# A change to a kernel

A Trainium2 kernel in raw Bass. Each change is traced through the code before it is run; then its result is given, and at the end why.

## The inputs

The reference program's inputs, by name, type and shape:

~~~text
L0_attn_x: float32 [16, 512, 128]
L0_attn_W_in: float32 [128, 512]
L0_attn_W_xp: float32 [256, 129]
L0_attn_W_B: float32 [64, 256]
L0_attn_W_C: float32 [64, 256]
L0_attn_W_out: float32 [256, 128]
L0_attn_D: float32 [256]
L0_attn_A_log: float32 []
L0_ffn_Wg: float32 [8, 128]
L0_ffn_ln_scale: float32 [8, 128]
L0_ffn_ln_bias: float32 [8, 128]
L0_ffn_W1: float32 [8, 128, 32]
L0_ffn_b1: float32 [8, 32]
L0_ffn_W2: float32 [8, 32, 128]
L0_ffn_b2: float32 [8, 128]
L1_attn_Wq: float32 [1024, 128]
L1_attn_Wk: float32 [1024, 128]
L1_attn_Wv: float32 [128, 128]
L1_attn_Wdl: float32 [192, 128]
L1_attn_Wdt: float32 [16, 128]
L1_attn_Wout: float32 [128, 128]
L1_attn_A_log: float32 [16]
L1_attn_dt_bias: float32 [16]
L1_attn_Lp: float32 [16, 12]
L1_attn_ln_g: float32 [128]
L1_attn_ln_b: float32 [128]
L1_ffn_wf: float32 [128, 128]
L1_ffn_uf: float32 [128, 128]
L1_ffn_bf: float32 [128]
L1_ffn_wi: float32 [128, 128]
L1_ffn_ui: float32 [128, 128]
L1_ffn_bi: float32 [128]
L1_ffn_wc: float32 [128, 128]
L1_ffn_uc: float32 [128, 128]
L1_ffn_bc: float32 [128]
L1_ffn_wo: float32 [128, 128]
L1_ffn_uo: float32 [128, 128]
L1_ffn_bo: float32 [128]
L1_ffn_in_c: float32 [128]
~~~

## The kernel

This version passes the check below. Parts that the changes do not touch are left out, as marked.

~~~python
import numpy as np
B, T, D = 16, 512, 128
TILES = T // 128
INNER, STATE = 256, 64
E, HID = 8, 32
H, HS, HD = 16, 64, 8
LEVELS = 10
CHUNK = 32
NODES = 32
EPS = 1e-5
BIG = 1e30
def _weight_columns():
# ... lines 13 to 32 left out
def build(nc, x, weights, consts, out):
# ... lines 34 to 40 left out
    with ExitStack() as ctx:
# ... lines 42 to 118 left out
        alpha = sb("alpha", 256)
# ... lines 120 to 143 left out
        POOL_ADDS = 9
# ... lines 145 to 154 left out
        names = """ident_loaded front_loaded products_loaded consts_loaded heads_loaded loaded folded setup_ps setup_ev bias_ready G_ps G_ready Gh_ready Gl_ready gates_xh_ready gates_xl_ready
# ... lines 156 to 162 left out
            lev_abs e4_ready alpha_steps vp_ready r_ps r_copied m_ps m_copied
# ... lines 164 to 167 left out
            cp_ps cp_ready end_loaded0 end_loaded1 end_loaded2 end_sum end_tanh end_add end_pool_add end_stored""".split()
        R = {n: sem(n) for n in names}
        def later(i, n=0):
            return not (isinstance(i, int) and i == 0 and n == 0)
# ... lines 172 to 182 left out
                stages(i, i + 1)
            last()
        @block.sync
        def _(sp):
            def first():
                load_x(0)
                heads, rest, front = wat["Wq"][0], cat["sel6"][0], wat["Wvdw"][0]
                sp.dma_start(K[:, 0:rest], consts[:, 0:rest]).then_inc(R["ident_loaded"], 16)
                sp.dma_start(W[:, 0:front], weights[:, 0:front]).then_inc(R["front_loaded"], 16)
                sp.dma_start(gx[:, 0:heads - kept], weights[:, kept:heads]).then_inc(R["products_loaded"], 16)
                sp.dma_start(K[:, rest:cwidth], consts[:, rest:cwidth]).then_inc(R["consts_loaded"], 16)
                sp.dma_start(gx[:, heads - kept:wwidth - kept], weights[:, heads:wwidth]).then_inc(R["heads_loaded"], 16)
                sp.dma_start(W[:, front:kept], weights[:, front:kept]).then_inc(R["loaded"], 16)
            def load_x(j):
                if later(j):
                    sp.wait_ge(R["x1_ready"], j)
                src = x[j:j + 1] if isinstance(j, int) else x[bass.ds(j, 1)]
                sp.dma_start(view(xin[:, :], "p (a k d) -> p a k d", a=1, d=D),
                             view(src, "a (k p) d -> p a k d", p=128)).then_inc(R["x_loaded"], 16)
            def row(dram, b):
                return view(dram[b:b + 1] if isinstance(b, int) else dram[bass.ds(b, 1)], "a p n -> p (a n)")
            def store_hx(i):
                sp.wait_ge(R["vdw_ready"], 4 * i + 4)
                sp.dma_start(view(row(hx_dram, i), "p (k d) -> p k d", d=D),
                             view(vdw[:, :], "p (k c) -> p k c", k=TILES)[:, :, 144:272]).then_inc(R["hx_stored"], 16)
            def store_res(i):
                sp.wait_ge(R["res_ready"], i + 1)
                sp.dma_start(row(res_dram, i), res[:, :]).then_inc(R["res_stored"], 16)
            def load(group, hx, rs):
                for b in range(*hx):
                    sp.dma_start(end_hx[b], row(hx_dram, b)).then_inc(R[f"end_loaded{group}"], 16)
                for b in range(*rs):
                    sp.dma_start(end_res[b], row(res_dram, b)).then_inc(R[f"end_loaded{group}"], 16)
            def stages(i, j):
                if j is not None:
                    load_x(j)
                if later(i):
                    store_res(i - 1)
                store_hx(i)
            def store(b, end_view, src):
                sp.dma_start(view(out[b], "(k p) d -> p k d", p=128)[:, end_view], view(src, "p (k d) -> p k d", d=D)[:, end_view])\
                    .then_inc(R["end_stored"], 16)
            def last():
                sp.wait_ge(R["res_stored"], 16 * (B - 2))
                sp.wait_ge(R["hx_stored"], 16 * (B - 1))
                sp.wait_ge(R["x1_ready"], B)
                sp.wait_ge(R["u1_ps"], B)
                load(0, (0, 9), (0, 9))
                sp.wait_ge(R["cp_ps"], 1)
                load(1, (13, 15), (0, 0))
# ... lines 233 to 238 stand in the diff
                whole = slice(0, TILES)
                for b in range(POOL_ADDS):
                    sp.wait_ge(R["end_pool_add"], b + 1)
                    store(b, whole, end_hx[b])
                for b in range(POOL_ADDS, B - 1):
                    sp.wait_ge(R["end_add"], b + 1 - POOL_ADDS)
                    store(b, whole, end_hx[b])
                for half in range(2):
                    sp.wait_ge(R["end_add"], B - POOL_ADDS + 1 + half)
                    store(B - 1, slice(2 * half, 2 * half + 2), end_hx[B - 1])
                sp.wait_ge(R["end_stored"], 16 * (B + 1))
            schedule(sp, first, stages, last)
        @block.tensor
        def _(pe):
            def delta_weights():
                pe.wait_ge(R["front_loaded"], 16)
                pe.wait_ge(R["products_loaded"], 16)
                for q in range(2):
                    mm = pe.matmul(P1[1][:, 0:128], w("WinT", 128 * q, 128 * q + 128),
                                   spread(w("wdelta", q, q + 1), [128, 128]), start=(q == 0), stop=(q == 1))
                mm.then_inc(R["setup_ps"], 1)
            def expert_bias():
                for e in range(E):
                    mm = pe.matmul(P1[0][32 * (e % 4):32 * (e % 4) + 32, e // 4:e // 4 + 1],
                                   w("W1", HID * e, HID * e + HID), w("lnb", e, e + 1), start=True, stop=True)
                pe.wait_ge(R["consts_loaded"], 16)
                rows, at, width = k("ident", 0, 32, 32), cat["expert"][0], E * HID + 3
                for c in range(4):
                    to = slice(32 * c, 32 * c + 32)
                    pe.matmul(P1[0][to, 2:2 + width], rows, K[0:32, at:at + width], start=True, stop=True)
                    mm = pe.matmul(P1[0][to, 2 + width:2 + width + D], rows, w("b2", rows=32), start=True, stop=True)
                mm.then_inc(R["setup_ps"], 1)
            def inner_products():
                for n in range(2):
                    rows = slice(64 * n, 64 * n + 64)
                    for q in range(2):
                        mm = pe.matmul(P1[3 + n][:, 256 * q:256 * q + 256],
                                       w("WxpT", 128 * q, 128 * q + 128)[rows, :], w("WBC")[rows, :],
                                       start=True, stop=True)
                mm.then_inc(R["setup_ps"], 1)
            def scan_weights():
                pe.wait_ge(R["setup_ev"], 4)
                for n in range(2):
                    for q in range(2):
                        mm = pe.matmul(P1[2 - n][:, 0:256], w("WinT", 128 * q, 128 * q + 128),
                                       tile(y, n, 512)[:, 256 * q:256 * q + 256], start=(q == 0), stop=(q == 1))
                    mm.then_inc(R["setup_ps"], 1)
            def fold_heads(order, m):
                bank = (0, 1, 3, 4)[order % 4]
                if order < 4:
                    pe.wait_ge(R["heads_loaded"], 16)
# ... lines 290 to 458 left out
            def left_halves(i):
                pe.wait_ge(R["vp_ready"], i + 1)
                low, high, at = slice(0, 64), slice(64, 128), (0, 512, 896, 1280)
                pe.wait_ge(R["gx_copied"], 16 * i + 15)
                for n in range(TILES):
                    if n == 2:
                        pe.wait_ge(R["gx_copied"], 16 * i + 16)
                    low_mm = pe.matmul(P1[(3, 0)[n // 2]][:, 256 * (n % 2):256 * (n % 2) + 256], tile(xn1, n)[low, :],
                                       vp[low, at[n]:at[n] + 256], start=True, stop=True)
                    high_mm = pe.matmul(tile(P1[4], n), tile(xn1, n)[high, :], vp[high, at[n]:at[n] + 128],
                                        start=True, stop=True)
                    if n % 2 == 1:
                        low_mm.then_inc(R["r_ps"], 1)
                high_mm.then_inc(R["r_ps"], 1)
                pe.wait_ge(R["r_copied"], 4 * i + 1)
                for a, n in enumerate((0, 2)):
                    pe.matmul(tile(P1[3], a), tile(xn1, n), vp[:, at[n] + 256:at[n] + 384], start=True, stop=True)
                pe.matmul(tile(P1[3], 2), tile(xn1, 0), vp[:, 384:512], start=True, stop=False)
                pe.matmul(tile(P1[3], 2), tile(xn1, 1), vp[:, at[1] + 256:at[1] + 384], start=False, stop=True)\
                    .then_inc(R["r_ps"], 1)
# ... lines 479 to 577 left out
            def stages(i, j):
# ... lines 579 to 606 left out
                if i is not None:
                    pair_scores(i, 0)
                    left_halves(i)
# ... lines 610 to 664 left out
            def last():
# ... lines 666 to 677 left out
                left_halves(i)
# ... lines 679 to 693 left out
        def _(act):
# ... lines 695 to 834 left out
                if later(i):
                    act.wait_ge(R["hx_stored"], 16 * i)
                for n in range(TILES):
                    act.wait_ge(R["vdw_ps"], 4 * i + n + 1)
                    act.activation(tile(vdw, n, VDW), P1[(2 + n) % 5][:, 0:VDW], ACT.Copy)\
                        .then_inc(R["vdw_ready"], 1)
            def heads(i, a, b):
                for h in range(a, b):
                    if h == 0:
                        if later(i):
                            act.wait_ge(R["s_ps"], 4 * i)
                    act.wait_ge(R["gx_ps"], 16 * i + h + 1)
                    act.activation(tile(gx, h, T), head_bank(h)[:, :], ACT.Copy).then_inc(R["gx_copied"], 1)
            def gate_logs(i):
                act.wait_ge(R["dt_in"], i + 1)
                act.activation(dts[:, 64:128], dts[:, 0:64], ACT.Abs).then_inc(R["dt_act"], 1)
                act.wait_ge(R["dt_act"], 3 * i + 1)
                act.activation(dts[:, 128:192], dts[:, 64:128], ACT.Exp, scale=-1.0).then_inc(R["dt_act"], 1)
                act.wait_ge(R["dt_act"], 3 * i + 2)
                act.activation(dts[:, 192:256], dts[:, 128:192], ACT.Ln, bias=1.0).then_inc(R["dt_act"], 1)
            def lam_logs(i):
                if later(i):
                    act.wait_ge(R["nodes_ready"], i)
                if later(i):
                    act.wait_ge(R["alpha_steps"], i)
                act.wait_ge(R["vdw_ready"], 4 * i + 4)
                act.activation(view(lam[:, :], "p (k c) -> p k c", k=TILES),
                               view(vdw[:, :], "p (k c) -> p k c", k=TILES)[:, :, 272:432], ACT.Abs)\
                    .then_inc(R["lam_steps"], 1)
                act.wait_ge(R["lam_steps"], 3 * i + 1)
                act.activation(lam[:, :], lam[:, :], ACT.Exp, scale=-1.0).then_inc(R["lam_steps"], 1)
                act.wait_ge(R["lam_steps"], 3 * i + 2)
                act.activation(lam[:, :], lam[:, :], ACT.Ln, bias=1.0).then_inc(R["lam_steps"], 1)
            def own_values(i):
                if later(i):
                    act.wait_ge(R["y1_ps"], 4 * i)
                else:
                    act.wait_ge(R["vbd_zero"], 1)
                for c in range(4):
                    p = slice(32 * c, 32 * c + 32)
                    cp = act.activation(view(vbd[p, :], "p (n g c v) -> p n g c v", n=TILES, g=4, c=4)[:, :, :, c],
                                        view(view(vdw[p, :], "p (n c) -> p n c", n=TILES)[:, :, 0:128],
                                             "p n (g v) -> p n g v", g=4), ACT.Copy)
                cp.then_inc(R["vbd_ready"], 1)
            def level_distance(i):
                act.wait_ge(R["cgc_ps"], i + 1)
                act.activation(lev[:, :], P1[2][:, 64:320], ACT.Abs).then_inc(R["lev_abs"], 1)
            def level_decay(i):
                act.wait_ge(R["lev_abs"], i + 1)
                if later(i):
                    act.wait_ge(R["vp_ready"], i)
# ... lines 886 to 897 stand in the diff
                if a == 0 and later(i):
                    act.wait_ge(R["m_ps"], 4 * i)
                    act.wait_ge(R["ob_ready"], i)
                    act.wait_ge(R["c_ready"], B if isinstance(i, int) else i)
                for n in range(a, b):
                    cols = 384 if n == 3 else 512
                    act.wait_ge(R["r_ps"], 4 * i + n + 1)
                    act.activation(rs[:, 512 * n:512 * n + cols], P1[(3, 0, 4, 3)[n]][:, 0:cols], ACT.Copy)\
                        .then_inc(R["r_copied"], 1)
            def node_matrices(i):
                act.wait_ge(R["nodesT_ready"], i + 1)
                for g in range(4):
                    act.wait_ge(R["m_ps"], 4 * i + g + 1)
                    src = view(P1[(4, 3)[g % 2]][:, 0:480], "p (a n e) -> p a n e", a=4, e=HD)
                    dst = view(ms[:, 0:1920], "p (n g a e) -> p g a n e", g=4, a=4, e=HD)[:, g]
                    for a in range(4):
                        cp = act.activation(dst[:, a], src[:, a], ACT.Copy)
                    cp.then_inc(R["m_copied"], 1)
            def project_out(i):
                act.wait_ge(R["ytT_ps"], i + 1)
                act.activation(ytT[:, :], P1[1][:, :], ACT.Copy).then_inc(R["ytT_ready"], 1)
            def recurrence(i, n):
                ps, done = (("f_ps", "tf_ready"), ("i_ps", "ti_ready"), ("g_ps", "tg_ready"))[n]
                act.wait_ge(R[ps], i + 1)
                act.activation((tf, ti, tg)[n][:, :], P0[n][:, :], ACT.Tanh, bias=w("gate_b", n, n + 1),
                               scale=(0.5, 0.5, 1.0)[n]).then_inc(R[done], 1)
            def end_tanh(b):
                act.wait_ge(R["end_sum"], b + 1)
                if b >= POOL_ADDS + 3:
                    act.wait_ge(R["end_add"], b - 2 - POOL_ADDS)
                act.activation(end_hx[b] if b < POOL_ADDS else P0[b % 3][:, :], end_hx[b], ACT.Tanh).then_inc(R["end_tanh"], 1)
            def stages(i, j):
                if i is not None:
                    values(i)
                if i is not None and j is not None:
                    rstd0(j)
                if i is not None:
                    heads(i, 0, 2)
                    gate_logs(i)
                    heads(i, 2, 4)
                if j is not None:
                    turned_n(j)
                if i is not None:
                    heads(i, 4, 5)
                if j is not None:
                    turned_h(j)
                if i is not None:
                    heads(i, 5, 6)
                    lam_logs(i)
                if i is not None:
                    heads(i, 6, 8)
                if j is not None:
                    delta(j)
                if i is not None:
                    heads(i, 8, 10)
                    level_distance(i)
                    heads(i, 10, 11)
                    level_decay(i)
                    heads(i, 11, 12)
                if j is not None:
                    xi_copy(j)
                if i is not None:
                    heads(i, 12, 14)
# ... lines 961 to 973 stand in the diff
                if j is not None:
                    gate_tanh(j, 0)
                    gate_tanh(j, 1)
                    gate_gelu(j, 0)
                    gate_gelu(j, 1)
                    logs()
                if j is not None:
                    rstd(j, mv1[:, :], sm1, "mv1_ready", "ln1_ready", "r1_ready")
                    if i is not None:
                        gelus()
                        recurrence(i, 0)
                        recurrence(i, 1)
                    turned1(j)
                    chunk_order(j)
                    high_part(j)
                    if i is not None:
                        recurrence(i, 2)
                        logs()
                if i is not None:
                    project_out(i)
            def last():
                i = B - 1
                values(i)
                gate_logs(i)
                lam_logs(i)
                rstd2(i - 1)
                heads(i, 0, 4)
                exps()
                recurrence(i, 0)
                recurrence(i, 1)
                heads(i, 4, 6)
                recurrence(i, 2)
                heads(i, 6, 8)
                level_distance(i)
# ... lines 1008 to 1017 stand in the diff
                    end_tanh(b)
                project_out(i)
                logs()
                rstd2(i)
            schedule(act, first, stages, last)
        @block.vector
        def _(dve):
            steps = [0]
            def step(ins):
                steps[0] += 1
                ins.then_inc(R["folded"], 1)
                dve.wait_ge(R["folded"], steps[0])
            def expert_weights():
                step(dve.tensor_scalar(hide[:, :], k("alpha_mask", 0, 1), -1e4, None, ALU.mult))
                step(dve.tensor_scalar(neg_ident[:, :], ident, -1.0, None, ALU.mult))
                for end in (k("sel6"), k("sel7")):
                    step(dve.tensor_tensor(end, end, ident, ALU.subtract))
                dve.wait_ge(R["setup_ps"], 2)
                step(dve.tensor_copy(th[:, 512:512 + E * HID + 3 + D], P1[0][:, 2:2 + E * HID + 3 + D]))
                dve.tensor_tensor(bias_u[:, :], P1[0][:, 0:2], w("b1"), ALU.add).then_inc(R["bias_ready"], 1)
                step(dve.tensor_tensor(view(expert_b[:, :], "p (c x) -> p c x", c=4),
                                       spread(th[:, 512:512 + E * HID].unsqueeze(1), [128, 4, E * HID]),
                                       spread(k("own_chunk").unsqueeze(2), [128, 4, E * HID]), ALU.mult))
                w1 = view(w("W1"), "p (e h) -> p e h", e=E)
                step(dve.tensor_tensor(w1, w1, spread(w("lns").unsqueeze(2), [128, E, HID]), ALU.mult))
                step(dve.tensor_scalar(w("Wout0"), w("Wout0"), 0.5, None, ALU.mult))
            def expert_sums():
                at = 512 + E * HID
                b2_part, b2 = th[:, at:at + 3], th[:, at + 3:at + 3 + D]
                first_part, part, rest, total = b2_b[:, 0:128], th[:, 0:128], th[:, 128:256], th[:, 256:384]
                step(dve.memset(total, 0.0))
                for n in range(3):
                    step(dve.tensor_copy(first_part, b2 if n == 0 else rest))
                    step(dve.tensor_copy(part, first_part))
                    if n < 2:
                        step(dve.tensor_tensor(rest, b2 if n == 0 else rest, part, ALU.subtract))
                    step(dve.scalar_tensor_tensor(total, part, b2_part[:, n:n + 1], total, ALU.mult, ALU.add))
                step(dve.tensor_tensor(view(b2_b[:, :], "p (c d) -> p c d", c=4), spread(total.unsqueeze(1), [128, 4, D]),
                                       spread(k("own_chunk").unsqueeze(2), [128, 4, D]), ALU.mult))
            def later_weights():
                step(dve.tensor_tensor_scan(upto[:, :], spread(ones[:, 0:1], [128, 128]), ident, 0.0, ALU.mult, ALU.add))
                dve.wait_ge(R["loaded"], 16)
                dl = w("Wvdw", 128, 288)
                step(dve.tensor_tensor(dl, dl, w("Lp"), ALU.mult))
                by_level = view(dl, "p (h l) -> p h l", l=LEVELS)
                step(dve.tensor_copy(view(th[:, 0:64], "p (l h) -> p h l", h=H), by_level[:, :, 6:10]))
                step(dve.tensor_copy(view(th[:, 64:160], "p (h l) -> p h l", l=6), by_level[:, :, 0:6]))
                step(dve.tensor_copy(w("Wvdw", 128, 272), w("Wvdw", 288, 432)))
                step(dve.tensor_copy(w("Wvdw", 272, 432), th[:, 0:160]))
                step(dve.tensor_scalar(w("gates_c"), w("gates_c"), 0.5, None, ALU.mult))
# ... lines 1068 to 1097 left out
            def first():
# ... lines 1099 to 1111 left out
                scans(0)
# ... lines 1113 to 1200 left out
            def scans(j):
                dve.wait_ge(R["decay0_ready"], j + 1)
                for q in range(2):
                    dve.wait_ge(R[f"bx{q}_ready"], j + 1)
                    dve.tensor_tensor_scan(tile(y, q, T), decay0[:, :], tile(y, q, T), 0.0, ALU.mult, ALU.add)\
                        .then_inc(R[f"h{q}_ready"], 1)
# ... lines 1207 to 1287 left out
                dve.wait_ge(R["lamx_ready"], i + 1)
                if later(i):
                    dve.wait_ge(R["lev_ps"], 4 * i)
                l = low_levels()
                own = view(lam_own[:, :], "p (m l) -> p m l", l=6)
                nd = view(nodes[:, :], "p (k h n) -> p k h n", k=TILES, n=NODES)
                at = 0
                for level in range(5, 0, -1):
                    count = CHUNK >> level
                    dve.tensor_tensor(nd[:, :, :, at:at + count], spread(l[:, :, :, level:level + 1], [128, TILES, H, count]),
                                      spread(member[:, at:at + count].unsqueeze(1).unsqueeze(1), [128, TILES, H, count]), ALU.mult)
                    at += count
                dve.tensor_copy(view(nodes[:, :], "p (m n) -> p m n", n=NODES)[:, :, at:at + 1], own[:, :, 5:6])\
                    .then_inc(R["nodes_ready"], 1)
            def node_rows(i):
                dve.wait_ge(R["nodes_ready"], i + 1)
                if later(i):
                    dve.wait_ge(R["lam_ps"], 2 * i)
                dve.transpose(nodesT[:, :], nodes[:, :]).then_inc(R["nodesT_ready"], 1)
            def token_sums(i):
                dve.wait_ge(R["cgT_ps"], i + 1)
                if later(i):
                    dve.wait_ge(R["diff_ready"], 4 * i)
                dve.tensor_copy(cgt[:, :], P1[2][:, 0:64]).then_inc(R["cgt_ready"], 1)
            def level_weights(i):
                high = view(view(lam[:, :], "p (k c) -> p k c", k=TILES)[:, :, 0:64], "p k (l h) -> p l k h", h=H)
                rows = lambda ap, n: view(ap, "p (l k h) -> p l k h", l=n, k=TILES)
                dve.wait_ge(R["lam_ready"], i + 1)
                dve.wait_ge(R["e4_ready"], i + 1)
                for n, at in enumerate((0, 128)):
                    dve.scalar_tensor_tensor(rows(tile(alpha, n, 64), 1)[:, 0], rows(e4[:, at:at + 64], 1)[:, 0],
                                             k("alpha_mask", TILES * n, TILES * n + 1), high[:, n], ALU.mult, ALU.mult)
                for n in (2, 3):
                    last = dve.tensor_tensor(rows(tile(alpha, n, 64), 1)[:, 0], rows(e4[:, 64 * n + 64:64 * n + 128], 1)[:, 0],
                                             high[:, n], ALU.mult)
                last.then_inc(R["alpha_steps"], 1)
            def token_rows(i):
                dve.wait_ge(R["cgt_ready"], i + 1)
                if later(i):
                    dve.wait_ge(R["y1_ps"], 4 * i)
                dve.transpose(view(pair[:, :], "p (m t) -> p m t", t=CHUNK), spread(cgt[:, :].unsqueeze(2), [128, 64, CHUNK]))\
                    .then_inc(R["cgrow_ready"], 1)
            def pair_lams(i, n):
                dve.wait_ge(R["decay_ready"], 4 * i + n + 1)
                dve.wait_ge(R["lam_ps"], 2 * i + n // 2 + 1)
                dve.tensor_tensor(tile(pair, n, 512), tile(pair, n, 512), P1[(2, 0)[n % 2]][:, :], ALU.mult)\
                    .then_inc(R["dlam_ready"], 1)
            def pair_weights(i, n):
                dve.wait_ge(R["s_ps"], 4 * i + n + 1)
                dve.wait_ge(R["dlam_ready"], 4 * i + n + 1)
                dve.tensor_tensor(tile(pair, n, 512), tile(pair, n, 512), P1[1][:, :], ALU.mult)\
# ... lines 1339 to 1344 stand in the diff
                    o = view(lv[:, 128 * at:128 * (at + count)], "p (l h e) -> p l h e", l=count, e=HD)
                    p = view(P1[0][:, 128 * at:128 * (at + count)], "p (l h e) -> p l h e", l=count, e=HD)
                    last = dve.tensor_tensor(o, p, spread(al[:, level:level + count].unsqueeze(3), [128, count, H, HD]),
                                             ALU.mult)
                last.then_inc(R["lev_ready"], 1)
                dve.wait_ge(R["lev_ready"], 4 * i + n + 1)
                count = sum(r[2] for r in runs)
                dve.tensor_reduce(lvs[:, :], view(lv[:, 0:128 * count], "p (l v) -> p v l", l=count), AX.X, ALU.add)\
                    .then_inc(R["levsum_ready"], 1)
            def own_heads(i, n):
                dve.wait_ge(R["y1_ps"], 4 * i + n + 1)
                if later(i, n // 2):
                    dve.wait_ge(R["y2_ps"], 4 * i + n - 1)
                dve.tensor_tensor(view(tile(ym, n % 2, 512), "p (m a e) -> p m a e", m=16, a=4),
                                  view(P1[3][:, :], "p (m a e) -> p m a e", m=16, a=4),
                                  spread(k("own_head").unsqueeze(1).unsqueeze(3), [128, 16, 4, HD]), ALU.mult)\
                    .then_inc(R["ym_ready"], 1)
            def tile_sum(i, n):
                dve.wait_ge(R["y2_ps"], 4 * i + n + 1)
                dve.wait_ge(R["levsum_ready"], 4 * i + n + 1)
                if n == 0:
                    if later(i):
                        dve.wait_ge(R["ytT_ps"], i)
                dve.tensor_tensor(tile(yt, n), lvs[:, :], P1[4][:, 0:128], ALU.add).then_inc(R["yt_ready"], 1)
            def attention_out(i):
                dve.wait_ge(R["wo_ps"], i + 1)
                dve.wait_ge(R["skip_ready"], i + 1)
                dve.tensor_tensor(ob[:, :], P1[1][:, :], skip[:, :], ALU.add).then_inc(R["ob_ready"], 1)
            def stats2(i):
                dve.wait_ge(R["ob_ready"], i + 1)
                stats(ob, st2, mv2, "st2_ready", "mv2_ready", i)
            def norm2(i):
                dve.wait_ge(R["r2_ready"], i + 1)
                normalise(skip, ob, mv2, sm2[:, 4:8]).then_inc(R["n_ready"], 1)
            def recurrence(i):
                dve.wait_ge(R["tf_ready"], i + 1)
                if later(i):
                    dve.wait_ge(R["c_ready"], i)
                dve.scalar_tensor_tensor(tf[:, :], tf[:, :], 1.0, cell[:, :], ALU.add, ALU.mult)
                dve.wait_ge(R["tg_ready"], i + 1)
                dve.wait_ge(R["ti_ready"], i + 1)
                dve.scalar_tensor_tensor(ti[:, :], ti[:, :], 1.0, tg[:, :], ALU.add, ALU.mult).then_inc(R["ig_ready"], 1)
                dve.wait_ge(R["ig_ready"], i + 1)
                dve.wait_ge(R["g_ps"], i + 1)
                dve.scalar_tensor_tensor(cell[:, :], tf[:, :], 0.5, ti[:, :], ALU.mult, ALU.add).then_inc(R["c_ready"], 1)
            def cell_out():
                dve.wait_ge(R["cp_ps"], 1)
                dve.tensor_tensor(view(c_out[:, :], "p (k d) -> p k d", d=D), view(P0[0][:, :], "p (k d) -> p k d", d=D),
                                  spread(w("bo").unsqueeze(1), [128, TILES, D]), ALU.add).then_inc(R["cp_ready"], 1)
            def end_add(b):
                dve.wait_ge(R["end_tanh"], b + 1)
                if b == POOL_ADDS:
                    dve.wait_ge(R["end_loaded2"], 16 * 5)
                if b == B - 2:
                    dve.wait_ge(R["res_ready"], B - 1)
                if b == B - 1:
                    dve.wait_ge(R["res_init"], B)
                dve.tensor_tensor(end_hx[b], P0[b % 3][:, :], end_res[b], ALU.add).then_inc(R["end_add"], 1)
            def stages(i, j):
                if j is not None:
                    norm0(j)
                if i is not None:
                    gate_inputs(i)
                if j is not None:
                    second_norm0(j)
                if i is not None:
                    gates1(i)
                    if later(i):
                        attention_out(i - 1)
                    token_sums(i)
                    token_rows(i)
                if j is not None:
                    turn_logits(j)
                if i is not None:
                    lam_sum(i)
                    fold_own(i)
# ... lines 1421 to 1445 stand in the diff
                    if later(i):
                        norm2(i - 1)
                    level_sum(i, 0)
                    tile_sum(i, 0)
                if j is not None:
                    gate0(j, 0)
                if i is not None:
                    own_heads(i, 1)
                    pair_weights(i, 2)
                    level_sum(i, 1)
                    tile_sum(i, 1)
                if j is not None:
                    gate0(j, 1)
                if i is not None:
                    own_heads(i, 2)
                    level_sum(i, 2)
                    pair_weights(i, 3)
                    tile_sum(i, 2)
                    level_sum(i, 3)
                if j is not None:
                    sum0(j)
                    norm1(j)
                if i is not None:
                    own_heads(i, 3)
                    tile_sum(i, 3)
                if j is not None:
                    low_part(j)
                if i is not None and j is not None:
                    recurrence(i)
            def last_attention_out():
                dve.wait_ge(R["wo_ps"], B)
                dve.wait_ge(R["res_ready"], B - 1)
                dve.tensor_tensor(ob[:, :], P1[1][:, :], xn1[:, :], ALU.add).then_inc(R["ob_ready"], 1)
            def last_norm():
                dve.wait_ge(R["mv2_ready"], B)
                for n in range(TILES):
                    last = dve.scalar_tensor_tensor(tile(skip, n), tile(ob, n), mv2[:, 2 * n:2 * n + 1], w("lng"),
                                                    ALU.subtract, ALU.mult)
                last.then_inc(R["n_ready"], 1)
                dve.wait_ge(R["r2_ready"], B)
                dve.wait_ge(R["n_ready"], B)
                dve.wait_ge(R["end_add"], B - POOL_ADDS)
                for n in range(TILES):
                    done = dve.scalar_tensor_tensor(tile(end_hx[B - 1], n), tile(skip, n), sm2[:, 4 + n:5 + n],
                                                    tile(end_hx[B - 1], n), ALU.mult, ALU.add)
                    if n % 2 == 1:
                        done.then_inc(R["end_add"], 1)
            def last():
                i = B - 1
                attention_out(i - 1)
                gate_inputs(i)
                stats2(i - 1)
                gates1(i)
                norm2(i - 1)
                token_sums(i)
                token_rows(i)
# ... lines 1502 to 1516 stand in the diff
                tile_sum(i, 0)
                own_heads(i, 1)
                pair_weights(i, 2)
                level_sum(i, 1)
                tile_sum(i, 1)
                end_add(POOL_ADDS)
                own_heads(i, 2)
                pair_weights(i, 3)
                level_sum(i, 2)
# ... lines 1526 to 1537 stand in the diff
                last_norm()
            schedule(dve, first, stages, last)
        @block.gpsimd
        def _(pool):
            def residual(j):
                pool.wait_ge(R["x1_ready"], j + 1)
                if later(j):
                    pool.wait_ge(R["res_stored"], 16 * j)
                pool.tensor_tensor(view(res[:, :], "p (k d) -> p k d", d=D), view(x1[:, :], "p (k d) -> p k d", d=D),
                                   spread(w("lnbias").unsqueeze(1), [128, TILES, D]), ALU.add).then_inc(R["res_init"], 1)
            def pair_differences(i):
                pool.wait_ge(R["loaded"], 16)
                pool.wait_ge(R["cgrow_ready"], i + 1)
                for n in range(TILES):
                    pw = view(tile(pair, n, 512), "p (m t) -> p m t", t=CHUNK)
                    pool.tensor_tensor(pw, pw, spread(cgt[:, H * n:H * n + H].unsqueeze(2), [128, H, CHUNK]), ALU.subtract)\
                        .then_inc(R["diff_ready"], 1)
            def level_values(i):
                if later(i):
                    pool.wait_ge(R["r_ps"], 4 * i)
                pool.wait_ge(R["e4_ready"], i + 1)
                at = 0
                for n, runs in enumerate((((0, 4),), ((0, 2), (3, 1)), ((0, 3),), ((0, 2),))):
                    v = view(vdw[:, VDW * n:VDW * n + 128], "p (h e) -> p h e", e=HD)
                    e = view(e4[:, 64:320], "p (l k h) -> p k l h", l=4, k=TILES)[:, n]
                    for level, count in runs:
                        last = pool.tensor_tensor(view(vp[:, at:at + 128 * count], "p (s h e) -> p s h e", s=count, e=HD),
                                                  spread(v.unsqueeze(1), [128, count, H, HD]),
                                                  spread(e[:, level:level + count].unsqueeze(3), [128, count, H, HD]),
                                                  ALU.mult)
                        at += 128 * count
                last.then_inc(R["vp_ready"], 1)
            def keep_skip(i):
                pool.wait_ge(R["loaded"], 16)
                if later(i):
                    pool.wait_ge(R["ob_ready"], i)
                pool.tensor_copy(skip[:, :], xn1[:, :]).then_inc(R["skip_ready"], 1)
            def finish(i):
                pool.wait_ge(R["n_ready"], i + 1)
                pool.tensor_tensor(view(skip[:, :], "p (k d) -> p k d", d=D), view(skip[:, :], "p (k d) -> p k d", d=D),
                                   spread(w("lng").unsqueeze(1), [128, TILES, D]), ALU.mult).then_inc(R["ng_ready"], 1)
                pool.wait_ge(R["ng_ready"], i + 1)
                pool.tensor_tensor(res[:, :], res[:, :], skip[:, :], ALU.add).then_inc(R["res_ready"], 1)
            def last_residual():
                pool.wait_ge(R["x1_ready"], B)
                pool.wait_ge(R["xn1_ready"], B)
                pool.tensor_tensor(view(x1[:, :], "p (k d) -> p k d", d=D), view(x1[:, :], "p (k d) -> p k d", d=D),
                                   spread(w("lnbias").unsqueeze(1), [128, TILES, D]), ALU.add).then_inc(R["res_init"], 1)
            def end_sum(b):
                rows = lambda ap: view(ap, "p (k d) -> p k d", d=D)
                hx = view(vdw[:, :], "p (k c) -> p k c", k=TILES)[:, :, 144:272] if b == B - 1 else rows(end_hx[b])
                pool.tensor_tensor(rows(end_hx[b]), hx, rows(c_out[:, :]), ALU.add).then_inc(R["end_sum"], 1)
            def end_add(b):
                pool.wait_ge(R["end_tanh"], b + 1)
                pool.tensor_tensor(end_hx[b], end_hx[b], end_res[b], ALU.add).then_inc(R["end_pool_add"], 1)
            def last():
# ... lines 1594 to 1606 left out
                for b in range(POOL_ADDS):
                    end_add(b)
# ... lines 1609 to 1643 left out
    alpha = np.zeros((128, 4, TILES), np.float32)
# ... lines 1645 to 1711 left out
~~~

## The check

Each version is built for the chip and then run in the instruction-level simulator with its race detector on. The run must end, and the outputs must be finite and agree with the reference within bounds. A version can fail by a data race, a semaphore race, a deadlock, NaN or inf, wrong values, a read of memory that it has not written, or a refusal by the build. The simulator fills memory that was never written with NaN and refuses most reads of bytes that still belong to an earlier tile. The race detector takes semaphore waits and drains, with what follows from them, as order. Queue order serves between TensorE's matmuls and transposes, except in the row-tile case below; on another engine it does not order a compute instruction's write after an earlier compute instruction's read, whatever the distance. It also counts as data races, when nothing orders them, two engines on one PSUM bank and 32-partition quadrant, reads included; two matmuls from different row tiles of one tiling mode into one bank and quadrant; and two Pool instructions in which different Q7 cores both read or both write the same 16 partitions, the cores being counted from each operand's start partition. A wait on an engine's compute instruction covers its earlier compute instructions. Most reads of SBUF or PSUM bytes last written under another tensor's name are refused, padding included.

## Change 1, to the kernel above

~~~diff
--- before.py
+++ after.py
@@ -233,6 +233,7 @@
                 sp.wait_ge(R["r_ps"], 4 * B)
                 load(1, (9, 13), (0, 0))
                 sp.wait_ge(R["nodes_ready"], B)
+                sp.wait_ge(R["alpha_steps"], B)
                 load(2, (0, 0), (13, 14))
                 sp.wait_ge(R["m_ps"], 4 * B)
                 load(2, (0, 0), (9, 13))
@@ -886,12 +887,12 @@
                 act.activation(e4[:, 0:64], lev[:, 0:64], ACT.Exp, scale=-1.0)
                 act.activation(e4[:, 64:128], lev[:, 0:64], ACT.Exp, bias=hide[:, 0:1], scale=-1.0)
                 act.activation(e4[:, 128:320], lev[:, 64:256], ACT.Exp, scale=-1.0).then_inc(R["e4_ready"], 1)
-            def pair_distance(i):
-                for n in range(TILES):
+            def pair_distance(i, a, b):
+                for n in range(a, b):
                     act.wait_ge(R["diff_ready"], 4 * i + n + 1)
                     act.activation(tile(pair, n, 512), tile(pair, n, 512), ACT.Abs).then_inc(R["diff_abs"], 1)
-            def pair_decay(i):
-                for n in range(TILES):
+            def pair_decay(i, a, b):
+                for n in range(a, b):
                     act.wait_ge(R["diff_abs"], 4 * i + n + 1)
                     act.activation(tile(pair, n, 512), tile(pair, n, 512), ACT.Exp, scale=-1.0).then_inc(R["decay_ready"], 1)
             def left_halves(i, a, b):
@@ -961,13 +962,18 @@
                 if j is not None:
                     decay(j)
                 if i is not None:
+                    pair_distance(i, 0, 2)
                     heads(i, 14, H)
+                    pair_distance(i, 2, TILES)
+                    pair_decay(i, 0, 1)
+                    left_halves(i, 0, 1)
+                    pair_decay(i, 1, 2)
+                    left_halves(i, 1, 3)
+                    pair_decay(i, 2, 3)
+                    left_halves(i, 3, TILES)
+                    pair_decay(i, 3, TILES)
                     if later(i):
                         rstd2(i - 1)
-                    pair_distance(i)
-                    left_halves(i, 0, 2)
-                    pair_decay(i)
-                    left_halves(i, 2, TILES)
                     own_values(i)
                     node_matrices(i)
                 gelus()
@@ -1008,10 +1014,14 @@
                 level_decay(i)
                 heads(i, 8, 11)
                 heads(i, 11, H)
-                pair_distance(i)
-                left_halves(i, 0, 2)
-                pair_decay(i)
-                left_halves(i, 2, TILES)
+                pair_distance(i, 0, TILES)
+                pair_decay(i, 0, 1)
+                left_halves(i, 0, 1)
+                pair_decay(i, 1, 2)
+                left_halves(i, 1, 3)
+                pair_decay(i, 2, 3)
+                left_halves(i, 3, TILES)
+                pair_decay(i, 3, TILES)
                 own_values(i)
                 node_matrices(i)
                 for b in range(B):
@@ -1339,6 +1349,8 @@
                     .then_inc(R["w_ready"], 1)
             def level_sum(i, n):
                 dve.wait_ge(R["lev_ps"], 4 * i + n + 1)
+                if n == 0:
+                    dve.wait_ge(R["alpha_steps"], i + 1)
                 al = view(alpha[:, :], "p (l k h) -> p k l h", l=4, k=TILES)[:, n]
                 runs = [[(0, 0, 2)], [(0, 0, 3)], [(0, 0, 2), (2, 3, 1)], [(0, 0, 4)]][n]
                 for at, level, count in runs:
@@ -1421,25 +1433,24 @@
                 if j is not None:
                     delta(j)
                 if i is not None:
-                    level_weights(i)
-                    if later(i):
-                        stats2(i - 1)
                     node_lams(i)
                     node_rows(i)
                 if j is not None:
                     scan_inputs(j)
+                    scans(j)
                 if i is not None:
                     pair_lams(i, 0)
                     pair_weights(i, 0)
                     pair_lams(i, 1)
-                if j is not None:
-                    scans(j)
-                if i is not None:
+                    if later(i):
+                        stats2(i - 1)
                     pair_lams(i, 2)
                     pair_lams(i, 3)
                 if j is not None:
                     scan_outs(j)
                     top1(j)
+                if i is not None:
+                    level_weights(i)
                 if i is not None:
                     own_heads(i, 0)
                     pair_weights(i, 1)
@@ -1502,15 +1513,15 @@
                 lam_sum(i)
                 fold_own(i)
                 recurrence(i)
-                level_weights(i)
                 dve.wait_ge(R["c_ready"], B)
                 node_lams(i)
+                node_rows(i)
                 cell_out()
-                node_rows(i)
                 pair_lams(i, 0)
                 pair_weights(i, 0)
                 for n in range(1, TILES):
                     pair_lams(i, n)
+                level_weights(i)
                 own_heads(i, 0)
                 pair_weights(i, 1)
                 level_sum(i, 0)
@@ -1526,12 +1537,10 @@
                 tile_sum(i, 2)
                 end_add(POOL_ADDS + 1)
                 level_sum(i, 3)
+                own_heads(i, 3)
                 end_add(POOL_ADDS + 2)
-                end_add(POOL_ADDS + 3)
-                own_heads(i, 3)
-                end_add(POOL_ADDS + 4)
                 tile_sum(i, 3)
-                for b in range(POOL_ADDS + 5, B):
+                for b in range(POOL_ADDS + 3, B):
                     end_add(b)
                 last_attention_out()
                 stats2(i)
~~~

### Trace

**Step 1. The hunks, in order.**
- Sync `last()`: adds `alpha_steps >= B` before `load(2, (0, 0), (13, 14))`.
- ACT helpers: `pair_distance` and `pair_decay` take a range `a, b`; they touch `pair`, `diff_abs`, `decay_ready`.
- ACT `stages`: `pair_distance(i, 0, 2)` goes before `heads(i, 14, H)`, decays and left halves interleave, `rstd2(i - 1)` follows them. Buffers: `pair`, `gx`, `rs`, `sm2`; banks P1[3], P1[0], P1[4].
- ACT `last`: the same interleaving.
- DVE `level_sum`: adds a wait on `alpha_steps` for n = 0.
- DVE `stages`: `level_weights(i)` goes after `top1(j)`, `stats2(i - 1)` after `pair_lams(i, 1)`, `scans(j)` before `pair_lams(i, 0)`.
- DVE `last`: `node_rows` precedes `cell_out`, `level_weights` follows the pair_lams loop.
- DVE end of `last`: `end_add(12)` and `end_add(13)` go after `tile_sum(i, 3)`.

**Step 2. Do the split ranges keep the counts?** Calls (0,2), (2,4) give `diff_ready` waits 4i+1..4i+4 and four `diff_abs` increments. Decays (0,1), (1,2), (2,3), (3,4) wait for `diff_abs` 4i+1..4i+4. At i = 0 these are 1..4, at i = 7 they are 29..32, at i = 15 they are 61..64. Each Exp follows the Abs of its tile through a semaphore. Left halves (0,1), (1,3), (3,4) still give n = 0, 1, 2, 3, and the guards under `a == 0` run once, before every `rs` write. Counts match.

**Step 3. Can ACT and PE block each other?** PE `left_halves` emits `r_ps` 4i+1 and 4i+2, then 4i+3 on `high_mm`, before its wait for `r_copied >= 4i + 1`. ACT copies n = 0 after decay 0, needing only the first. It copies n = 1 and 2 next; both counts are reachable without further ACT work. The fourth `r_ps` needs only copy n = 0. PE also needs `gx_copied` 16i+16, which `heads(i, 14, H)` supplies before any left half. P1[3] is rewritten only after `r_copied` 4i+1, so the bank read of n = 0 is over. No cycle in these lines.

**Step 4. May `pair_distance(i, 0, 2)` stall before the last two heads?** It needs `diff_ready` 4i+2. Pool waits for `loaded` and `cgrow_ready >= i + 1`. DVE `token_rows(i)` needs `cgt_ready` and `y1_ps >= 4i`; `token_sums` needs `cgT_ps >= i + 1`, and ahead of it `attention_out(i - 1)` needs `wo_ps >= i`. None names head 14 or 15. A stall would need PE to issue cgT or wo behind a head whose bank waits for copies 14 or 15, or Pool to put a later job in front. PE's and Pool's `stages` order is left out. `level_distance` already waits for `cgc_ps` between heads 9 and 10, which places the neighbouring P1[2] product early, but cgT and wo are not shown. This stays open as a small risk.

**Step 5. Can `rstd2(i - 1)` and `stats2(i - 1)` cross?** `stats2(i - 1)` now sits after `pair_lams(i, 1)`, needing `decay_ready` 4i+2 and `lam_ps` 2i+1. ACT emits 4i+2 before `rstd2`. P1[0], the second lam bank, is emptied of left-half data by copy n = 1, also before `rstd2`. `norm2(i - 1)` on DVE comes later still and waits for `r2_ready`. `own_values`, after `rstd2`, feeds `y1_ps`, which `own_heads(i, 0)` needs, past `stats2`. The order is consistent on both sides.

**Step 6. Does `alpha` still have its order?** Write: `level_weights(i)`, last instruction increments `alpha_steps`. Read: `level_sum(i, 0)` now waits for `alpha_steps >= i + 1`, and that covers the three earlier writes. Overwrite: `level_sum(i - 1, 3)` read `alpha` and incremented `lev_ready`, and DVE then did `dve.wait_ge(R["lev_ready"], 4 * i + n + 1)` before its reduce. So the next `level_weights` follows that read by a wait, not merely by queue order.

**Step 7. `lam` and `e4` are now read much later; who overwrites them?** ACT `lam_logs(i)` has both `nodes_ready >= i` and `alpha_steps >= i` before its Abs into `lam`. `level_decay(i)` writes `e4` with a wait on `vp_ready` only, but `lam_logs(i)` precedes it on ACT, in `stages` and in `last`, so its `alpha_steps` wait already holds that queue. At i = 1 both need `alpha_steps` 1, given in stage 0. Closed by the second guard of `lam_logs`.

**Step 8. Did `node_lams` lean on the `lam_ready` wait that moved away?** It keeps `lamx_ready >= i + 1`. The producers `lam_sum(i)` and `fold_own(i)` are left out. If `fold_own` reads `lam`, it must wait for it itself, but this is not visible. Its `nodes` overwrite follows transpose i-1 through `lev_ps >= 4 * i`, if `lev_ps` follows `ms`, which ACT filled after `nodesT_ready`.

**Step 9. The tail loads.** `load(2, (0, 0), (13, 14))` was formerly ordered after `level_weights` through `nodes_ready`, since the wait covered earlier DVE work. That cover is lost and the new wait restores it; `load(2, (0, 0), (9, 13))` follows on the same sequencer. `load(1, ...)` waits for `cp_ps` and `r_ps`, which did not cover `level_weights` before either: it stood after `recurrence(i)`. `cell_out` writes `c_out` now ahead of `level_weights`; the allocation of `c_out` is left out.

**Step 10. Was anything covered by `r_copied` that now is not?** `r_copied` 4i+4 used to come after every decay, and now precedes `pair_decay(i, 3, TILES)`. The decays touch only `pair`, whose next access waits for `decay_ready >= 4 * i + n + 1`. `rstd2` also lost that cover, but its consumer waits for `r2_ready`.

**Step 11. `scans(j)` earlier.** It waits for `decay0_ready` and `bx{q}_ready`. ACT runs `decay(j)` ahead of `pair_distance`, and `scan_inputs(j)` is directly in front on DVE. Nothing in it waits for pair work. An `h0_ready` or `h1_ready` wait no longer implies `dlam_ready` 4i+2; the waits on them are unseen.

**Step 12. The final adds.** `end_tanh(15)` waits for `end_add >= 4`, the add for b = 12, now after `tile_sum(i, 3)`. That sum needs `y2_ps` 64, `levsum_ready` 64 and `ytT_ps` 15. `own_heads(i, 3)` comes before it and needs no tanh. `project_out` follows the tanhs on ACT, but no sum waits for it. Tanh 12, 13, 14 need adds 9, 10, 11, all issued before `tile_sum(i, 3)`. The P0 reuse distance of three is kept. The store order by b is unchanged, so the counts match `b + 1 - POOL_ADDS`.

**Step 13. Operands.** No new operand or memory kind appears; Pool gains no PSUM access.

**Step 14. Weighing.** The riskiest access is the late read of `lam`, `e4` and write of `alpha`. It is closed by `act.wait_ge(R["alpha_steps"], i)`, the new `level_sum` wait and the new sync wait. Left over are a possible stall through unseen PE order (step 4) and unseen producers or overlays (steps 8, 9, 11). No printed line leads to a fault, so the forecast is a pass.

Verdict before the run: it passes the check (chance of passing: 82 in 100).

### Result

The version passed the check.

## Why change 1 passed

A near version failed with a data race:

~~~text
RaceCondition: Single-core race (core 0)
READ(alpha) without proper synchronization with prior op WRITE(alpha) which is DVE instruction #184, but this READ is only synchronized with DVE instructions through #181.
Prior Instruction I-2397 : DVE TensorScalarPtr wait:S[e4_ready]>=1 out=[dt.float32@alpha_set:[[256, 128], [1, 64]]] in=[dt.float32@e4_set:[[320, 128], [1, 64]], dt.float32@K_set+744:[[1047, 128], [1, 1]], dt.float32@lam_set:[[640, 128], [160, 4], [1, 16]]] op0=AluOpType.mult reverse0=False op1=AluOpType.mult reverse1=False apply_transpose=False is_tensor_scalar_addr=False is_scalar_tensor_tensor=True is_tensor_tensor_scan=False negate_second_output=False 
[cut]
~~~

From that version to this one:

~~~diff
--- before.py
+++ after.py
@@ -234,4 +234,5 @@
                 load(1, (9, 13), (0, 0))
                 sp.wait_ge(R["nodes_ready"], B)
+                sp.wait_ge(R["alpha_steps"], B)
                 load(2, (0, 0), (13, 14))
                 sp.wait_ge(R["m_ps"], 4 * B)
@@ -1349,4 +1350,6 @@
             def level_sum(i, n):
                 dve.wait_ge(R["lev_ps"], 4 * i + n + 1)
+                if n == 0:
+                    dve.wait_ge(R["alpha_steps"], i + 1)
                 al = view(alpha[:, :], "p (l k h) -> p k l h", l=4, k=TILES)[:, n]
                 runs = [[(0, 0, 2)], [(0, 0, 3)], [(0, 0, 2), (2, 3, 1)], [(0, 0, 4)]][n]
~~~

`level_weights(i)` now stands after the `pair_lams` calls, close ahead of `level_sum(i, 0)`: only `own_heads(i, 0)`, `pair_weights(i, 1)` and, in `stages` under `later(i)`, `norm2(i - 1)` stand between. In the old order it came before `node_lams(i)`. The increment of `nodes_ready`, and the likely chain through `nodesT_ready`, `m_ps` and `m_copied` to `lev_ps`, covered the `alpha` writes as earlier DVE work. After the move that chain starts before the writes.

The other waits before the read do not replace it: `dlam_ready >= 4 * i + 2` covers DVE only through `pair_lams(i, 1)`. What closes the gap is `dve.wait_ge(R["alpha_steps"], i + 1)` under `if n == 0`. The increment sits on the last of the four writes, and by the check's rule a wait on an engine's compute instruction covers its earlier compute instructions.

The near version lacks that wait. Its message shows a READ(alpha) against DVE instruction #184, synchronized only through #181. I-2397 is the first masked product of `level_weights`, writing 64 columns of `alpha`. The reader is cut off; it is likely `level_sum(0, 0)`.

The deciding rule, that queue order on DVE is no order for the detector, comes from the check and the message. The Trainium skill (VectorE, on DRAIN) measured stale same-engine reads that one intervening DVE op removes, and at least two stand here. Harm on a chip is therefore doubtful, and was not run.

The trace in hindsight. The forecast was right. Step 6 decided it: it pairs the `alpha` writes with the new wait in `level_sum`, the line whose absence gave the near race.

Step 7 is false where it says `level_decay(i)` writes `e4` "with a wait on `vp_ready` only": it also waits for `lev_abs >= i + 1`. Step 12 is false where it says `tile_sum(i, 3)` needs "`ytT_ps` 15": that wait stands under `if n == 0`, so only `tile_sum(i, 0)` makes it.

Steps 4, 8, 9 and 11 rested partly on left-out lines: PE and Pool order, `lam_sum` and `fold_own`, the place of `c_out`, and the waits on `h0_ready` and `h1_ready`. The pass settles these doubts for the simulator; no chip run is shown.

To carry over. When a producer is moved later on VectorE, past an instruction whose increment used to cover its writes, check that each reader, on the same engine too, is still behind a wait that covers those writes, such as one on the producer's own semaphore, or behind an explicit drain.
